# Two mixture-of-experts layers with a shared expert around multi-head attention

A Trainium2 kernel in raw Bass, and a series of changes to it. Each change is traced through the code, then its result is given.

Raw per-engine programs run two mixture-of-experts layers, f = 0 and f = 1, with an attention phase between them, and the residual stays in SBUF as `m.X`. In each layer the PE, ACT and DVE run 24 pairs of routed tiles in `tiles`, plus a shared expert in four steps: `gate_up`, a Silu, `shared_mul`, a high/low split in `shared_hi` and `shared_lo`, `down` and `shared_add`. Routed rows land in SBUF by DMA, and `combine_block` adds them to `m.X`; SP stores each half batch of the second layer. Eight PSUM banks and a few SBUF regions, among them `m.hT`, `m.hT2` and `m.xT`, are reused between these uses. Only counting semaphores such as `h`, `h_lo`, `dn`, `x_add` and `comb1` order the engines.

## The inputs

The reference program's inputs, by name, type and shape:

~~~text
L0_attn_x: float32 [4, 512, 256]
L0_attn_wq_codes: float32 [256, 2048]
L0_attn_wq_scales: float32 [8, 2048]
L0_attn_bq: float32 [2048]
L0_attn_wk_codes: float32 [256, 2048]
L0_attn_wk_scales: float32 [8, 2048]
L0_attn_bk: float32 [2048]
L0_attn_wv_codes: float32 [256, 2048]
L0_attn_wv_scales: float32 [8, 2048]
L0_attn_bv: float32 [2048]
L0_attn_wo_codes: float32 [2048, 256]
L0_attn_wo_scales: float32 [64, 256]
L0_attn_bo: float32 [256]
L0_ffn_router_w: float32 [16, 256]
L0_ffn_gate_w: float32 [16, 256, 128]
L0_ffn_up_w: float32 [16, 256, 128]
L0_ffn_down_w: float32 [16, 128, 256]
L0_ffn_shared_gate_w: float32 [256, 256]
L0_ffn_shared_up_w: float32 [256, 256]
L0_ffn_shared_down_w: float32 [256, 256]
~~~

## The kernel

This version passes the check below. Parts that the changes do not touch are left out, as marked.

~~~python
from contextlib import ExitStack
import concourse.bass as bass
from concourse import mybir
P = 128
F32 = mybir.dt.float32
F32R = mybir.dt.float32r
BF16 = mybir.dt.bfloat16
F16 = mybir.dt.float16
I32 = mybir.dt.int32
U32 = mybir.dt.uint32
ALU = mybir.AluOpType
ACT = mybir.ActivationFunctionType
AX_X = mybir.AxisListType.X
SP_ENGINE = mybir.EngineType.SP
PE_ENGINE = mybir.EngineType.PE
POOL_ENGINE = mybir.EngineType.Pool
B, S, D = 4, 512, 256
NTOK = B * S
NT = NTOK // P
KT = D // P
H, HD = 16, 128
QB = S // P
NE, TOPK, FE, FS = 16, 2, 128, 256
HG = 4
NG = H // HG
UNITS = B * H
LN_EPS = 1e-5
ROOT_SEED = float(0x5F3759DF)
SM_SCALE = float(HD) ** -0.5
P_SCALE = 2.0 ** 15
RUNS = 3
SEG = RUNS * NE
REGION = NTOK + P
SPARE = NE * REGION
XROWS = SPARE + P
FILL = P * NE // P
NR = 48
NPAIR = NR // 2
W_SH = KT * 2 * FS + (FS // P) * D
W_EX = KT * 2 * FE + D
CH = W_EX
SH_CHUNKS = W_SH // CH
NCHUNK = SH_CHUNKS + NE
STAGES = 4
RESULTS = 3
EARLY = (1, 2)
FIRST_PRE = 3
SECOND_PRE = 9
PART = 2 * HD
PARTS_G = 4 * HG
C_ID, C_IOTA, C_S = 0, 128, 144
C_T = C_S + SEG + 1
C_FILL = C_T + 2
C_ROW = C_FILL + 2
WORDS = NR // 4
C_NEED = C_ROW + NPAIR + WORDS
C_N = C_NEED + NPAIR
GROUPS = (1, 3) + 5 * (4,)
FIRST_RUN = 4
assert ((QB - 1) * S * TOPK - NE * (P - 1)) / P > 2 * FIRST_RUN - 1
MOST = 20
assert ((QB - 1) * S * TOPK + NE * (P - 1)) // P <= 2 * MOST
BLANKS = -(-(NR - 2 * FIRST_RUN) * P // REGION)
COMBINE_AT = {21: (0, 1, 2), 22: (3, 4, 5), 23: (6, 7)}
SLOW_FROM = 9
O_XT = 0
O_SH = O_XT + 2 * KT * NTOK
O_Z = O_SH + 2 * W_SH
O_SMALL = O_Z + NE * 2 * W_EX
O_T1 = O_Z + 25600
R_WORDS = O_SMALL + 3072
Y_WORDS = NT * D
O_PM = Y_WORDS
O_RAW = O_PM + QB * S
WORK = O_RAW + 3 * CH
def wait(eng, sem, value):
    if value > 0:
        eng.wait_ge(sem, value)
class Carver:
    def __init__(self, tensor, start=0):
        self.t, self.at = tensor, start
    def cut(self, words):
        a = self.t[:, self.at:self.at + words]
        self.at += words
        return a
class Steps:
    def __init__(self, eng, sem):
        self.eng, self.sem, self.n = eng, sem, 0
    def did(self, ins):
        ins.then_inc(self.sem, 1)
        self.n += 1
    def settle(self):
        self.eng.wait_ge(self.sem, self.n)
    def link(self, ins):
        self.did(ins)
        self.settle()
class Views:
    pass
SEMAPHORES = (
# ... lines 100 to 110 left out
def build(nc, t):
    with ExitStack() as ctx:
        def sb(name, shape, dt=F32):
            return ctx.enter_context(nc.sbuf_tensor(name, shape, dt))
        m = Views()
        m.X = sb("X", [P, NT, D])
        with nc.sbuf_tensor("under_sh", [P, O_SH], F32), \
             nc.sbuf_tensor("turned0", [P, 2, 2, 2, QB, P], F16) as turned0, \
             nc.sbuf_tensor("under_1", [P, O_T1 - O_SH - QB * S], F32), \
             nc.sbuf_tensor("turned1", [P, 2, 2, 2, QB, P], F16) as turned1:
            m.turned = (turned0, turned1)
        R = sb("R", [P, R_WORDS], F32R)
# ... lines 123 to 153 left out
        m.bank = [ctx.enter_context(nc.psum_tensor(f"bank{i}", [P, 512], F32)) for i in range(8)]
        m.xs_dram = [nc.dram_tensor(f"xs_dram{f}", (XROWS, D), F32, kind="Internal").ap() for f in range(2)]
        m.xs_words = [xs.rearrange("n (d w) -> (n d) w", w=1) for xs in m.xs_dram]
        m.y_tiles = nc.dram_tensor("y_tiles", (NR * P, D), F32, kind="Internal").ap()
        m.sh_dram = nc.dram_tensor("sh_dram", (P, 2 * W_SH), F32, kind="Internal").ap()
        m.w_dram = nc.dram_tensor("w_dram", (NE, P, 2 * W_EX), F32, kind="Internal").ap()
# ... lines 160 to 164 left out
        c = Carver(R, O_SMALL)
        m.hT = c.cut(2 * 2 * S).rearrange("p (j l n) -> p j l n", j=2, l=2)
        c = Carver(R, O_SMALL)
        m.xsT = c.cut(2 * 2 * 2 * KT * P).rearrange("p (b l j n) -> p b l j n", b=2, l=2, j=2)
# ... lines 169 to 176 left out
        m.oT = c.cut(2 * S).rearrange("p (l n) -> p l n", l=2)
        assert c.at == O_T1 and O_T1 + QB * S <= R_WORDS and QB * S <= 2 * W_SH
        Yw = work[:, 0:Y_WORDS]
        m.rows = Yw.rearrange("p (t d) -> p t d", t=NT)
# ... lines 181 to 197 left out
        assert CH <= 4 * D
        m.sg_first = Pw[:, 4 * D:4 * D + 2 * S].rearrange("p (j n) -> p j n", j=2)
        c = Carver(Pw)
        m.dnb = c.cut(RESULTS * 2 * D).rearrange("p (b n) -> p b n", b=RESULTS)
        m.hr = c.cut(4 * P).rearrange("p (b j n) -> p b j n", b=2, j=2)
        Rw = work[:, O_RAW:WORK]
        m.stg = [Rw[:, i * CH:(i + 1) * CH] for i in range(3)] + [Pw[:, 0:CH]]
        c = Carver(Rw, 3 * CH - 3 * QB * NE)
        m.lg_sb = c.cut(2 * QB * NE)
        m.rk_sb = c.cut(QB * NE)
        m.hT2 = m.xT[:, :, :, 0:S].rearrange("p l j n -> p j l n")
        m.raw = Rw[:, 0:2 * 4 * PART].rearrange("p (c b n) -> p c b n", c=2, b=4)
        s = {}
        def sem(name):
            s[name] = ctx.enter_context(nc.semaphore(name if len(name) > 2 else f"a_{name}"))
            return s[name]
        for name in SEMAPHORES:
            sem(name)
        m.x_in = [sem(f"x_in{i}") for i in range(QB)]
        m.staged = [sem(f"staged{i}") for i in range(STAGES)]
        m.xs_in = [sem(f"xs_in{i}") for i in range(NT // 2)]
        m.put = [sem(f"put{i}") for i in range(RESULTS)]
        m.y_first = [sem(f"y_first{i}") for i in range(B)]
        m.y_in = [sem(f"y_in{i}") for i in range(B)]
        m.raw_in = [sem(f"raw_in{i}") for i in range(4)]
# ... lines 223 to 225 left out
        def _(sp):
            sync_program(nc, sp, t, m, s)
        @block.gpsimd
        def _(pool):
            pool_program(nc, pool, m, s)
        @block.scalar
        def _(act):
            act_program(nc, act, t, m, s)
        @block.vector
        def _(dve):
            dve_program(nc, dve, m, s)
        @block.tensor
        def _(pe):
            pe_program(nc, pe, m, s)
XS_F = 32 * (NR // NT)
PUT_F = 16 * (NPAIR // RESULTS)
STORE_AT = 11
PART_AT = {13: 0, 15: 1, 17: 2, 19: 3}
COUNT = (2 * QB * NE, 2 * QB * NE + NT * NE)
TABLE = (COUNT[1], COUNT[1] + NPAIR + WORDS)
def chunk_place(m, c):
    if c < SH_CHUNKS:
        return [m.Wsh[:, l, c * CH:(c + 1) * CH] for l in range(2)]
    return [m.We[:, c - SH_CHUNKS, l, :] for l in range(2)]
def shared_banks(f, step):
    return (6, 0) if f == 0 and step < EARLY[0] else (0, 6)
def shared_place(m, f, k):
    if k < 2 * EARLY[f]:
        return m.sg_first[:, k % 2].rearrange("p (i d) -> p i d", i=2)
    return m.sg_later[:, k % 2]
def turned_h(m, f, step):
    return m.hT2 if (f, step) == (1, 1) else m.hT
LANDING = {(0, 0): 0, (0, 2): 2, (0, 3): 3, (1, 0): 0, (1, 1): 1}
def landing(m, f, b, k, i):
    if (f, b) in LANDING:
        q, half = LANDING[f, b], i % 2
        at = q * S + half * D
        return m.xT[:, k, i // 2, at:at + D].bitcast(F32)
    if (f, b) == (1, B - 1):
        return m.yx[:, k, i, :]
    return m.yb[:, 0, k, i, :]
def s_bank(m, qb):
    return m.bank[2 + qb]
def halves(a):
    return a.rearrange("p (i d) -> p i d", i=2)
def batch_of(u):
    return (u // HG) % B
def group_of(u):
    return u // (HG * B)
LATE = {2: ("Ta", 1, 0), 3: ("V", 4), 4: ("V", 6), 6: ("Ta", 2, 0), 7: ("V", 8), 8: ("V", 10),
        10: ("Ta", 3, 0), 11: ("V", 12), 12: ("V", 14),
        55: ("V", 58), 56: ("T1", 0, 0), 57: ("L1", 0), 58: ("V", 61), 59: ("V", 63), 60: ("T1", 1, 0),
        61: ("L1", 1), 63: ("T1", 2, 0)}
END = {2: ("Ta", 1, 1), 3: ("V", 5), 4: ("V", 7), 6: ("Ta", 2, 1), 7: ("V", 9), 8: ("V", 11),
# ... lines 280 to 283 left out
PERIODS = UNITS + 2
COMBINE = {2: (2, 0), 3: (2, 1), 6: (3, 0), 7: (3, 1)}
STATS = {0: ("a", 1), 4: ("a", 2), 8: ("a", 3), 54: ("1", 0), 58: ("1", 1)}
STATS_END = {61: ("1", 2)}
CHOOSE = {57: 0, 61: 1}
CHOSEN = {59: 0, 62: 1}
RSTD = {u + 1: x for u, x in list(STATS.items()) + list(STATS_END.items())}
def weight_work():
    work = {1: [("o", 0, 0)], 2: [("o", 0, 1)], 3: [("o", 0, 2)], 4: [("o", 0, 3)]}
    for g in range(1, NG):
        first = 16 * g
        for hh in range(HG):
            at = 4 + hh // 2 if g == 1 else first - 8 + hh // 2
            work.setdefault(at, []).append(("v", g, hh))
        for hh in range(HG):
            work.setdefault(first - HG + hh, []).extend([("q", g, hh), ("k", g, hh)])
        for hh in range(HG):
            work.setdefault(first + max(0, hh - 1), []).append(("o", g, hh))
    return work
WEIGHTS_AT = weight_work()
FETCH_LAST = {1: (0, 1, 2), 2: (3, 4, 5), 3: (6, 7)}
BIAS_O = {18: (0,), 19: (1, 2), 20: (3,)}
PRESPLIT = {21: 0, 22: 1, 23: 2, 26: 3, 27: 4, 33: 5, 34: 6, 35: 7, 36: 8, 37: 9, 38: 10, 39: 11, 42: 12, 43: 13,
            49: 14, 50: 15}
assert sorted(PRESPLIT.values()) == list(range(NE))
EMPTY_FROM = 3
def part_of(kind, g, hh):
    return g * PARTS_G + {"v": hh, "q": HG + 2 * hh, "k": HG + 2 * hh + 1, "o": 3 * HG + hh}[kind]
def whole_block(m, u, l, kb):
    return m.turned[u % 2][:, :, :, l, kb, :]
def whole_into(m, l, kb):
    return m.PT[:, l, kb, :].rearrange("p (h q n) -> p h q n", h=2, q=2)
def sync_program(nc, sp, t, m, s):
    def x_load(q):
        sp.dma_start(m.X[:, QB * q:QB * q + QB, :], t["x"][q * S:(q + 1) * S, :]
                     .rearrange("(p t) d -> p t d", p=P)).then_inc(m.x_in[q], 16)
    def chunk(c):
        wait(sp, s["w_lo"], c - STAGES + 1)
        sp.dma_start(m.stg[c % STAGES], t["ffn_w"][:, c * CH:(c + 1) * CH]).then_inc(m.staged[c % STAGES], 16)
# ... lines 323 to 334 left out
    def empty_spare():
        sp.dma_start(m.xs_dram[1][SPARE:XROWS, :], t["empty"][:, 0:D]).then_inc(s["empty"], 16)
# ... lines 337 to 349 left out
    def part(n):
        b = n % 4
        wait(sp, s["wprep"], n - 3)
        sp.dma_start(m.raw[:, :, b, :], t["parts"][n].rearrange("p (c n) -> p c n", c=2)).then_inc(m.raw_in[b], 16)
    def tile_loads(f):
        sp.wait_ge(s[f"toff{f}"], 1)
        sp.wait_ge(s["scat0"], 16 * TOPK * (NT - QB) * (f + 1))
        done = 0
        for group in GROUPS:
            if done == FIRST_RUN:
                sp.wait_ge(s["scat_3"], 16 * TOPK * QB * (f + 1))
                sp.wait_ge(s["empty"], 32 if f else 16)
                sp.wait_ge(s[f"fill{f}"], 16)
            _, words = nc.values_load_multi_w_load_instructions(
# ... lines 364 to 380 left out
    def presplit(e):
        wait(sp, s["pre_mul"], 2 * (e - 1))
        sp.dma_start(m.pre_raw[:, e % 2, :], t["ffn_w"][:, W_SH + e * W_EX:W_SH + (e + 1) * W_EX])\
            .then_inc(s["pre_in"], 16)
    def presplit_out(e):
        sp.wait_ge(s["pre_mul"], 2 * (e + 1))
        sp.dma_start(m.w_dram[e], m.pre_w.rearrange("p l n -> p (l n)")).then_inc(s["pre_out"], 16)
# ... lines 388 to 396 left out
    def expert(e):
        sp.dma_start(m.We[:, e].bitcast(F32).rearrange("p l n -> p (l n)"), m.w_dram[e]).then_inc(s["e_in"], 16)
    sp.wait_ge(s["dn"], 2 * QB)
    sp.wait_ge(s["sh_out"], 16)
    for u in range(UNITS):
        flip(u, 0)
        flip(u, 1)
        if u in PRESPLIT:
            presplit_out(PRESPLIT[u])
        for kind, g, hh in WEIGHTS_AT.get(u + 1, ()):
            part(part_of(kind, g, hh))
        if u == 11:
# ... lines 409 to 438 left out
    sp.wait_ge(s["o"], UNITS)
    for e in (13, 14, 15, 5, 6, 7):
        expert(e)
    sp.wait_ge(s["y"], UNITS - 1)
    expert(10)
    sp.wait_ge(s["y"], UNITS)
    expert(11)
    tile_loads(1)
    for b in range(B):
        out_v = t["out"][b * S:(b + 1) * S, :].rearrange("(p t) d -> p t d", p=P)
        for h in range(2):
            sp.wait_ge(s["comb1"], 2 * b + h + 1)
            if b == B - 1:
                sp.wait_ge(s["x_add"], 4 * QB - 1 + h)
            n = QB * b + 2 * h
            sp.dma_start(out_v[:, 2 * h:2 * h + 2, :], m.X[:, n:n + 2, :]).then_inc(s["out"], 16)
    sp.wait_ge(s["out"], 2 * 16 * B)
def pool_program(nc, pool, m, s):
    rows_of = lambda q: m.rows[:, QB * q:QB * q + QB, :]
    def to_experts(f, q, k):
        for i in range(QB):
            n = QB * q + i
            nc.gpsimd.indirect_dma_start(
                out=m.xs_dram[f], out_offset=bass.IndirectOffsetOnAxis(ap=m.pos[:, k, n:n + 1], axis=0),
                in_=rows_of(q)[:, i, :], in_offset=None).then_inc(s["scat0" if q < QB - 1 else "scat_3"], 16)
    def fetch(f, b, j):
        k, i = j // QB, j % QB
# ... lines 466 to 497 left out
    def scaled(kind, g, hh):
        n = part_of(kind, g, hh)
        pool.wait_ge(m.raw_in[n % 4], 16 * (n // 4 + 1))
        codes, scales = m.raw[:, 0, n % 4, :], m.raw[:, 1, n % 4, :]
        if kind == "q":
            st.link(nc.gpsimd.tensor_scalar(scales, scales, SM_SCALE, None, ALU.mult))
        st.link(nc.gpsimd.tensor_tensor(codes, codes, scales, ALU.mult))
    def halved(kind, g, hh):
# ... lines 506 to 510 left out
        else:
            hi, lo = (m.Wh[:, hh, "qko".index(kind), l, :] for l in range(2))
            src = codes
            if g > 0:
                pool.wait_ge(s["y" if kind == "o" else kind], 16 * g - 3 + hh)
        st.link(nc.gpsimd.tensor_copy(hi, src))
        nc.gpsimd.tensor_tensor(lo, src, hi.bitcast(F32), ALU.subtract).then_inc(s["wprep"], 1)
    def weights(kind, g, hh):
        scaled(kind, g, hh)
        halved(kind, g, hh)
    def cast(u, l, kb):
        nc.gpsimd.tensor_copy(whole_into(m, l, kb), whole_block(m, u, l, kb)).then_inc(s["cast_pool"], 1)
# ... lines 523 to 574 left out
    def place(q, k, i):
        n = QB * q + i
        nc.gpsimd.indirect_dma_start(
            out=m.xs_dram[1], out_offset=bass.IndirectOffsetOnAxis(ap=m.pos[:, k, n:n + 1], axis=0),
            in_=rows_of(q)[:, i, :], in_offset=None).then_inc(s["scat0" if q < QB - 1 else "scat_3"], 16)
    def scatters(q, js):
        for j in js:
            place(q, j // QB, j % QB)
    for t in range(1, UNITS + 1):
# ... lines 584 to 591 left out
        for b in BIAS_O.get(t, ()):
# ... lines 593 to 595 left out
            xb = m.X[:, QB * b:QB * b + QB, :]
            nc.gpsimd.tensor_tensor(xb, xb, m.bo.unsqueeze(1).broadcast_to([P, QB, D]), ALU.add).then_inc(s["bo"], 1)
        if t in PRESPLIT:
            presplit(PRESPLIT[t])
# ... lines 600 to 652 left out
def act_program(nc, act, t, m, s):
# ... lines 654 to 669 left out
    def xt_hi(ph, q, kt, bk):
        act.wait_ge(s[f"xt{ph}"], KT * q + kt + 1)
        if ph == "a" and q in (2, 3):
            act.wait_ge(s["comb0"], q + 1)
        nc.scalar.activation(m.xT[:, 0, kt, q * S:(q + 1) * S], bank[bk][:], ACT.Copy).then_inc(s[f"xt_hi{ph}"], 1)
    rows_of = lambda q: m.rows[:, QB * q:QB * q + QB, :]
    split = iter(range(NCHUNK))
    def split_hi(count):
        for _, c in zip(range(count), split):
            act.wait_ge(m.staged[c % STAGES], 16 * (c // STAGES + 1))
            nc.scalar.activation(chunk_place(m, c)[0], m.stg[c % STAGES], ACT.Copy).then_inc(s["w_hi"], 1)
    def shared(f, k):
        act.wait_ge(s["gu"], 2 * QB * f + k + 1)
        wait(act, s["h_lo"], 2 * QB * f + k - 1)
        nc.scalar.activation(shared_place(m, f, k), halves(bank[4 + k % 2][:]), ACT.Silu).then_inc(s["silu"], 1)
    def shared_hi(f, k):
        act.wait_ge(s["h"], 2 * QB * f + k + 1)
        wait(act, s["dn"], 2 * QB * f + 2 * (k // 2))
        nc.scalar.activation(halves(turned_h(m, f, k // 2)[:, k % 2, 0, :]), shared_place(m, f, k), ACT.Copy).then_inc(s["h_hi"], 1)
    def tiles(f):
        for p in range(-1, NPAIR + 2):
            if p + 1 < NPAIR:
                b = (p + 1) % 2
                act.wait_ge(s["r_xt"], NPAIR * f + p + 2)
                wait(act, s["r_gu"], NPAIR * f + p)
                nc.scalar.activation(m.xsT[:, b, 0].rearrange("p j n -> p (j n)"), bank[b][:], ACT.Copy)\
                    .then_inc(s["r_xhi"], 1)
            if f == 1 and p == -1:
                shared_hi(1, 2)
                shared_hi(1, 3)
            if 0 <= p < NPAIR:
                b = p % 2
                act.wait_ge(s["r_gu"], NPAIR * f + p + 1)
                wait(act, s["r_ht"], NPAIR * f + p - 1)
                if f == 1 and p == 0:
                    act.wait_ge(s["h_lo"], 2 * QB + 4)
                gate = bank[2 + b][:].rearrange("p (j n) -> p j n", j=2)[:, :, 0:FE]
                nc.scalar.activation(m.hr[:, b], gate, ACT.Silu).then_inc(s["r_silu"], 1)
            if 0 <= p - 1 < NPAIR:
                b = (p - 1) % 2
                act.wait_ge(s["r_ht"], NPAIR * f + p)
                wait(act, s["r_dn"], NPAIR * f + p - 2)
                nc.scalar.activation(m.hrT[:, b, 0, :], bank[4 + b][:, 0:2 * P], ACT.Copy)\
                    .then_inc(s["r_hhi"], 1)
            if 0 <= p - 2:
                b = (p - 2) % RESULTS
                act.wait_ge(s["r_dn"], NPAIR * f + p - 1)
                wait(act, m.put[b], PUT_F * f + 16 * ((p - 2) // RESULTS))
                nc.scalar.activation(m.dnb[:, b], bank[6 + p % 2][:], ACT.Copy).then_inc(s["r_ev"], 1)
    def choice_weights(f):
        act.wait_ge(s[f"hot{f}"], QB)
        nc.scalar.activation(m.dl[:, 1, :], m.dl[:, 0, :], ACT.Exp).then_inc(s["e2"], 1)
    def xt_his(ph, q, bk):
        for kt in range(KT):
            xt_hi(ph, q, kt, bk + kt)
# ... lines 725 to 771 left out
    def v_hi(n, bk=0):
        act.wait_ge(s["v"], n + 1)
        wait(act, s["o"], 4 * (n // 4) - 4)
        nc.scalar.activation(m.V[:, n // 4 % 2, 0, n % 4, :], bank[bk][:], ACT.Copy).then_inc(s["v_hi"], 1)
# ... lines 776 to 781 left out
    def exp_(u, qb):
        act.wait_ge(s["max"], 4 * u + (qb + 1))
        wait(act, s["rsum"], 2 * (u - 1) + qb // 2 + 1)
        nc.scalar.activation(s_bank(m, qb)[:], s_bank(m, qb)[:], ACT.Exp, bias=m.mx[:, qb:qb + 1], scale=1.0,
                             accum_out=m.sm[:, qb:qb + 1]).then_inc(s["exp"], 1)
    def scaled(u, half):
        done = 4 * u + 2 * half + 2
        pair = slice(2 * half, 2 * half + 2)
        act.wait_ge(s["exp"], done)
        nc.scalar.activation(m.sm[:, pair], m.sm[:, pair], ACT.Copy, scale=1.0 / P_SCALE).then_inc(s["sums"], 1)
    def p_a(u, qb):
        act.wait_ge(s["rsum"], 2 * u + qb // 2 + 1)
        wait(act, m.flipped[qb // 2], 16 * u)
        nc.scalar.activation(m.planes[:, qb, 0, :], s_bank(m, qb)[:], ACT.Copy, scale=m.ri[:, qb:qb + 1])\
            .then_inc(s["p_a"], 1)
# ... lines 797 to 883 left out
def dve_program(nc, dve, m, s):
# ... lines 885 to 888 left out
    def block_statistics(q, i):
        st.did(v_.bn_stats(m.stats[:, i, :], X[:, QB * q + i, :]))
    def statistics(ph, q):
        for i in range(QB):
            block_statistics(q, i)
        all_blocks(q)
    def all_blocks(q):
        st.settle()
        for i in range(QB):
            st.did(v_.bn_aggr(m.mv[:, QB * q + i, :], m.stats[:, i, :]))
        st.settle()
    def variance(ph, q):
        v_.tensor_scalar(m.ln[:, q % 2, 0, :], m.mv[:, QB * q:QB * q + QB, 1], LN_EPS, None, ALU.add)\
            .then_inc(s[f"ve{ph}"], 1)
    lnact = [0]
    def rstd(ph, q):
# ... lines 905 to 912 left out
        v_.scalar_tensor_tensor(out=m.rstd[:, 1, tiles], in0=m.mv[:, tiles, 0], scalar=-1.0,
                                in1=m.rstd[:, 0, tiles], op0=ALU.mult, op1=ALU.mult).then_inc(s[f"rstd{ph}"], 1)
    def rstd_step(u, step):
        if u not in RSTD:
            return
# ... lines 918 to 946 left out
    def normalize(ph, q, dst, tiles):
        for i in tiles:
            n = QB * q + i
            v_.tensor_scalar(dst[:, i, :], X[:, n, :], m.mv[:, n, 0:1], m.rstd[:, 0, n:n + 1],
                             ALU.subtract, ALU.mult).then_inc(s[f"xn_dve{ph}"], 1)
    def xt_lo(ph, q, kt, bk):
        dve.wait_ge(s[f"xt_hi{ph}"], KT * q + kt + 1)
        part = m.xT[:, :, kt, q * S:(q + 1) * S]
        v_.tensor_tensor(part[:, 1], bank[bk][:], part[:, 0].bitcast(F32), ALU.subtract)\
            .then_inc(s[f"xt_lo{ph}"], 1)
    split = iter(range(NCHUNK))
    def split_lo(count):
        for _, c in zip(range(count), split):
            hi, lo = chunk_place(m, c)
            dve.wait_ge(s["w_hi"], c + 1)
            v_.tensor_tensor(lo, m.stg[c % STAGES], hi.bitcast(F32), ALU.subtract).then_inc(s["w_lo"], 1)
    iota = m.iota.unsqueeze(1).unsqueeze(1).broadcast_to([P, TOPK, QB, NE])
    def choose(f, q, L):
        best_two(f, q, L)
        marked(f, q)
# ... lines 967 to 998 left out
    def counted(f, cnt):
        dve.wait_ge(s["cnt"], f + 1)
        for q in (2, 3):
            st.did(v_.reduce_sum(count[:, q, :], cnt[:, 0:QB * (q + 1), :].rearrange("p t e -> p e t"), AX_X))
        st.settle()
    def counted_first(cnt):
        for q in range(2):
            st.did(v_.reduce_sum(count[:, q, :], cnt[:, 0:QB * (q + 1), :].rearrange("p t e -> p e t"), AX_X))
# ... lines 1007 to 1021 left out
    def needs(f):
# ... lines 1023 to 1039 left out
        st.link(v_.reduce_sum(stores, flat[:, 0:B * NPAIR].rearrange("p (n j) -> p n j", n=B * RESULTS), AX_X))
        v_.tensor_scalar(m.need[:], stores[0:1, :], 16.0, float(PUT_F * f), ALU.mult, ALU.add).then_inc(s["need"], 1)
    def in_tiles(f, k, q):
        tokens = slice(QB * q, QB * q + QB)
        if f == 0:
            dve.wait_ge(s["pos0"], QB)
        else:
            dve.wait_ge(s["posp"], 2)
            dve.wait_ge(s["pos1"], 2)
        st.settle()
        over = m.hot[:].rearrange("p a b c d -> p (a b c d)")[:, 0:QB * SEG].rearrange("p (t e) -> p t e", e=SEG)
        st.link(v_.tensor_tensor(over, m.pos[:, k, tokens].unsqueeze(2).broadcast_to([P, QB, SEG]),
                                 m.begin[:, 0:SEG].unsqueeze(1).broadcast_to([P, QB, SEG]), ALU.is_ge))
        st.link(v_.tensor_tensor(over, over, m.shift[:].unsqueeze(1).broadcast_to([P, QB, SEG]), ALU.mult))
        st.link(v_.reduce_sum(m.skipped, over, AX_X))
        v_.tensor_tensor(m.gpos[:, k, tokens], m.pos[:, k, tokens], m.skipped, ALU.add).then_inc(s["gpos"], 1)
    def tables(f):
        past, off = m.tt[:, 0:1], m.tt[:, 1:2]
        st.did(v_.tensor_copy(m.upto[:, 0], count[:, 2]))
        st.link(v_.tensor_scalar(m.upto[:, 1:3], count[:, 2:4], float(P - 1), None, ALU.add))
        st.link(v_.tensor_scalar(m.upto, m.upto, 7, None, ALU.logical_shift_right))
        st.did(v_.scalar_tensor_tensor(out=by_run(m.begin[:, 0:SEG])[:, 1:RUNS], in0=m.upto[:, 0:RUNS - 1], scalar=float(P),
                                       in1=base.unsqueeze(1).broadcast_to([P, RUNS - 1, NE]), op0=ALU.mult, op1=ALU.add))
        st.did(v_.tensor_copy(length[:, 0:NE], m.upto[:, 0]))
        st.link(v_.tensor_tensor(by_run(length)[:, 1:RUNS], m.upto[:, 1:RUNS], m.upto[:, 0:RUNS - 1], ALU.subtract))
        st.did(v_.tensor_tensor_scan(cum, m.one[:, 0:SEG], length, 0.0, ALU.mult, ALU.add))
        st.link(v_.tensor_tensor(ahead, m.begin[:, 1:SEG + 1], m.begin[:, 0:SEG], ALU.subtract))
        st.link(v_.scalar_tensor_tensor(out=ahead, in0=length, scalar=float(-P), in1=ahead, op0=ALU.mult, op1=ALU.add))
        st.link(v_.tensor_scalar(m.shift, cum, c1[:, C_T:C_T + 1], None, ALU.is_le))
        st.did(v_.reduce_sum(past, m.shift, AX_X))
        st.link(v_.tensor_tensor(ahead, m.shift, ahead, ALU.mult))
        st.link(v_.reduce_sum(m.tt[:, 3:4], ahead, AX_X))
        v_.tensor_scalar(off, m.tt[:, 3:4], c1[:, C_T + 1:C_T + 2], float(SPARE), ALU.add, ALU.min)\
            .then_inc(s["tt"], 1)
    def tables_row(f):
        dve.wait_ge(s["row"], f + 1)
        at = TABLE[0]
        v_.tensor_copy(m.toff[:], bank[2][0:1, at:at + NPAIR]).then_inc(s[f"toff{f}"], 1)
        v_.tensor_copy(m.words[:], bank[2][0:1, at + NPAIR:TABLE[1]]).then_inc(s[f"toff{f}"], 1)
    def choice_weights(f):
        e2, a = m.dl[:, 1, :], m.dl[:, 2, :]
        dve.wait_ge(s["e2"], f + 1)
        st.link(v_.tensor_scalar(a, e2, 2.0, 2.0, ALU.mult, ALU.add))
        st.link(v_.reciprocal(m.wt[:, 0, :], a))
        st.link(v_.tensor_tensor(m.wt[:, 1, :], m.wt[:, 0, :], e2, ALU.mult))
    def shared_h(f, k):
        shared_mul(f, k)
        shared_lo(f, k)
    def shared_mul(f, k):
        dve.wait_ge(s["silu"], 2 * QB * f + k + 1)
        sg = shared_place(m, f, k)
        v_.tensor_tensor(sg, halves(bank[shared_banks(f, k // 2)[0] + k % 2][:]), sg, ALU.mult).then_inc(s["h"], 1)
    def shared_lo(f, k):
        j, sg = k % 2, shared_place(m, f, k)
        dve.wait_ge(s["h_hi"], 2 * QB * f + k + 1)
        v_.tensor_tensor(halves(turned_h(m, f, k // 2)[:, j, 1, :]), sg, halves(turned_h(m, f, k // 2)[:, j, 0, :].bitcast(F32)), ALU.subtract)\
            .then_inc(s["h_lo"], 1)
    def shared_add(f, step):
        for i in range(2):
            dve.wait_ge(s["dn"], 2 * QB * f + 2 * step + i + 1)
            x2 = X[:, QB * step + 2 * i:QB * step + 2 * i + 2, :].rearrange("p t d -> p (t d)")
            v_.scalar_tensor_tensor(out=x2, in0=bank[shared_banks(f, step)[1] + i][:], scalar=0.5, in1=x2, op0=ALU.mult, op1=ALU.add)\
                .then_inc(s["x_add"], 1)
    def tiles(f):
        for p in range(-1, NPAIR + 1):
            if p + 1 < NPAIR:
                b = (p + 1) % 2
                dve.wait_ge(s["r_xhi"], NPAIR * f + p + 2)
                v_.tensor_tensor(m.xsT[:, b, 1].rearrange("p j n -> p (j n)"), bank[b][:],
                                 m.xsT[:, b, 0].rearrange("p j n -> p (j n)").bitcast(F32), ALU.subtract)\
                    .then_inc(s["r_xlo"], 1)
            if f == 1 and p == -1:
                shared_lo(1, 2)
                shared_lo(1, 3)
            if f == 1 and p == 1:
                shared_add(1, 1)
            if 0 <= p < NPAIR:
                b = p % 2
                dve.wait_ge(s["r_silu"], NPAIR * f + p + 1)
                up = bank[2 + b][:].rearrange("p (j n) -> p j n", j=2)[:, :, FE:2 * FE]
                v_.tensor_tensor(m.hr[:, b], up, m.hr[:, b], ALU.mult).then_inc(s["r_h"], 1)
            if p == 0:
                shifts()
            if p == 1:
                needs(f)
            if p - 2 in range(B * TOPK):
                in_tiles(f, p % TOPK, (p - 2) // TOPK)
            if p == B * TOPK + 2:
                choice_weights(f)
            if 0 <= p - 1:
                b = (p - 1) % 2
                dve.wait_ge(s["r_hhi"], NPAIR * f + p)
                v_.tensor_tensor(m.hrT[:, b, 1, :], bank[4 + b][:, 0:2 * P], m.hrT[:, b, 0, :].bitcast(F32),
                                 ALU.subtract).then_inc(s["r_hlo"], 1)
            for j in COMBINE_AT.get(p, ()):
                combine_block(f, 0, j // QB, j % QB)
    def combine_block(f, b, k, i):
        if i == 0:
            dve.wait_ge((m.y_first, m.y_in)[k][b], 16 * QB * (f + 1))
            if k == 0 and (f, b) != (1, B - 1):
                dve.wait_ge(s["x_add"], 2 * QB * f + 2 * (b + 1))
            st.settle()
        n = QB * b + i
        ins = v_.scalar_tensor_tensor(out=X[:, n, :], in0=landing(m, f, b, k, i), scalar=m.wt[:, k, n:n + 1],
                                      in1=X[:, n, :], op0=ALU.mult, op1=ALU.add)
        if f == 1 and k == 1 and i % 2 == 1:
            ins.then_inc(s["comb1"], 1)
        elif f == 0 and k == 1 and i == QB - 1:
            ins.then_inc(s["comb0"], 1)
        else:
            st.did(ins)
    def combine_half(f, b, k):
        for i in range(QB):
            combine_block(f, b, k, i)
    def combined(b):
        dve.wait_ge(s["comb0"], b + 1)
        st.settle()
    def xt_los(ph, q, bk):
        for kt in range(KT):
            xt_lo(ph, q, kt, bk + kt)
# ... lines 1160 to 1162 left out
    CNT = te3(bank[2][:, COUNT[0]:COUNT[1]])
# ... lines 1164 to 1238 left out
    def v_lo(n, bk=0):
        dve.wait_ge(s["v_hi"], n + 1)
        par = n // 4 % 2
        v_.tensor_tensor(m.V[:, par, 1, n % 4, :], bank[bk][:], m.V[:, par, 0, n % 4, :].bitcast(F32), ALU.subtract)\
            .then_inc(s["v_lo"], 1)
# ... lines 1244 to 1249 left out
    def max_(u, qb):
        dve.wait_ge(s["s"], 4 * u + (qb + 1))
        wait(dve, s["exp"], 4 * u + qb - 3)
        v_.reduce_max(m.mx[:, qb:qb + 1], s_bank(m, qb)[:], AX_X, negate=True).then_inc(s["max"], 1)
# ... lines 1254 to 1260 left out
    def p_b(u, qb):
        dve.wait_ge(s["p_a"], 4 * u + (qb + 1))
        wait(dve, m.flipped[qb // 2], 16 * u)
        v_.scalar_tensor_tensor(out=m.planes[:, qb, 1, :], in0=s_bank(m, qb)[:], scalar=m.ri[:, qb:qb + 1],
                                in1=m.planes[:, qb, 0, :], op0=ALU.mult, op1=ALU.subtract).then_inc(s["p_b"], 1)
# ... lines 1266 to 1295 left out
    def turned_end(u):
        return u in END and END[u][0] in ("Ta", "T1")
# ... lines 1298 to 1332 left out
    for u in range(1, PERIODS):
# ... lines 1334 to 1358 left out
        if u < UNITS:
# ... lines 1360 to 1366 left out
            between(u, 3)
        if 5 <= u < UNITS and u % 4 == 1:
            y_add(u // 4 - 1)
        if u in STATS_END:
            ph, q = STATS_END[u]
            dve.wait_ge(s["y_add"], 13 + q)
            st.settle()
            statistics(ph, q)
            variance(ph, q)
# ... lines 1376 to 1379 left out
    dve.wait_ge(s["y_add"], UNITS // 4)
    st.settle()
    statistics("1", 3)
    variance("1", 3)
# ... lines 1384 to 1390 left out
    positions(1, 3, K0)
    counted(1, CNT)
    tables(1)
    tables_row(1)
    behind()
    counted_first(CNT)
    shared_lo(1, 0)
    shared_lo(1, 1)
    shared_mul(1, 2)
    shared_mul(1, 3)
    shared_add(1, 0)
    tiles(1)
    shared_h(1, 4)
    combine_half(1, 1, 0)
    shared_h(1, 5)
    combine_half(1, 1, 1)
    shared_h(1, 6)
    shared_add(1, 2)
    combine_half(1, 2, 0)
    shared_h(1, 7)
    combine_half(1, 2, 1)
    combine_half(1, 3, 0)
    combine_half(1, 3, 1)
    dve.wait_ge(s["comb1"], 2 * B)
    st.settle()
    shared_add(1, 3)
def product(nc, out, pairs, first=True):
    n = len(pairs)
    for i, (ah, al, bh, bl) in enumerate(pairs):
        nc.tensor.matmul(out, ah, bh, start=(i == 0 and first), stop=False)
        nc.tensor.matmul(out, ah, bl, start=False, stop=False)
        last = nc.tensor.matmul(out, al, bh, start=False, stop=(i == n - 1))
    return last
def pe_program(nc, pe, m, s):
    bank, xT, ident = m.bank, m.xT, m.ident
    def transposed(ph, q, kt, bk, src):
        for i in range(QB):
            last = nc.tensor.transpose(bank[bk][:, i * P:(i + 1) * P], src[:, i, kt * P:(kt + 1) * P], ident)
        last.then_inc(s[f"xt{ph}"], 1)
    rows_of = lambda q: m.rows[:, QB * q:QB * q + QB, :]
    xna = lambda b: m.xna[:, b % 2]
    def logits(f, q, out):
        n = 2 * NE
        for kt in range(KT):
            pe.wait_ge(s[f"xt_lo{f}"], KT * q + kt + 1)
            both, hi = m.rw[:, kt].rearrange("p l e -> p (l e)"), m.rw[:, kt, 0, :]
            for i in range(QB):
# ... lines 1438 to 1441 left out
                if kt > 0:
                    last = nc.tensor.matmul(out[:, i * n:(i + 1) * n], xT[:, 0, kt, tok], both, start=False,
                                            stop=i == QB - 1)
        last.then_inc(s[f"lg{f}"], 1)
    def ranks(f, q, out):
        pe.wait_ge(s[f"hot{f}"], q + 1)
# ... lines 1448 to 1456 left out
    def counts(f, out):
        nc.tensor.matmul(out, m.one[:], m.A[:].rearrange("p t e -> p (t e)")[:, NE:(NT + 1) * NE], start=True, stop=True)\
            .then_inc(s["cnt"], 1)
    def tables_row(f):
        pe.wait_ge(s["tt"], f + 1)
        at, row = TABLE[0], m.cst[:, C_ROW:C_ROW + NPAIR + WORDS]
        nc.tensor.matmul(bank[2][0:1, at:at + NPAIR], m.tt[:, 1:2], row[:, 0:NPAIR], start=True, stop=True)
        nc.tensor.matmul(bank[2][0:1, at + NPAIR:TABLE[1]], m.tt[:, 0:1], row[:, NPAIR:], start=True, stop=True)\
            .then_inc(s["row"], 1)
    Wg = [m.Wsh[:, l, 0:W_SH - 2 * D].rearrange("p (k g n) -> p k g n", k=KT, g=2) for l in range(2)]
    Wd = [m.Wsh[:, l, W_SH - 2 * D:W_SH].rearrange("p (j n) -> p j n", j=2) for l in range(2)]
    def gate_up(f, k):
        step, j = k // 2, k % 2
        wait(pe, s["h"], 2 * QB * f + k - 1)
        tok = slice(step * S, (step + 1) * S)
        for g, out in ((0, bank[4 + j]), (1, bank[shared_banks(f, step)[0] + j])):
            last = product(nc, out[:], [(Wg[0][:, kt, g, j * P:(j + 1) * P], Wg[1][:, kt, g, j * P:(j + 1) * P],
                                         xT[:, 0, kt, tok], xT[:, 1, kt, tok]) for kt in range(KT)])
        last.then_inc(s["gu"], 1)
    def down(f, step):
        pe.wait_ge(s["h_lo"], 2 * QB * f + step * 2 + 2)
        h_ = turned_h(m, f, step)
        for i in range(2):
            wait(pe, s["x_add"], 2 * QB * f + 2 * (step - 1) + i + 1)
            for qb in (2 * i, 2 * i + 1):
                tok = slice(qb * P, (qb + 1) * P)
                last = product(nc, bank[shared_banks(f, step)[1] + i][:, (qb % 2) * D:(qb % 2 + 1) * D],
                               [(h_[:, j, 0, tok], h_[:, j, 1, tok], Wd[0][:, j, :], Wd[1][:, j, :])
                                for j in range(2)])
            last.then_inc(s["dn"], 1)
    def tile_words(f):
        pe.wait_ge(s[f"toff{f}"], 2)
        _, word = nc.values_load_multi_w_load_instructions(
            m.words[0:1, :], engines=[PE_ENGINE], min_val=0, max_val=(1 << 24) - 1,
            skip_runtime_bounds_check_because="only six-bit fields masked to an expert's number are used")
        return word
    def tiles(f, word):
        def expert(tile):
            return pe.snap((word[tile // 4] >> (6 * (tile % 4))) & (NE - 1), min_val=0, max_val=NE - 1)
        for p in range(-1, NPAIR + 2):
            if p + 1 < NPAIR:
                b = (p + 1) % 2
                wait(pe, s["r_xlo"], NPAIR * f + p)
                if f == 1 and p < 1:
                    pe.wait_ge(s["h"], 2 * QB + p + 4)
                pe.wait_ge(m.xs_in[(p + 1) % (NT // 2)], XS_F * f + 32 * ((p + 1) // (NT // 2) + 1))
                for j in range(2):
                    i = 2 * (p + 1) + j
                    for kt in range(KT):
                        at = (j * KT + kt) * P
                        last = nc.tensor.transpose(bank[b][:, at:at + P], m.rows[:, i % NT, kt * P:(kt + 1) * P], ident)
                last.then_inc(s["r_xt"], 1)
            if 0 <= p < NPAIR:
                b = p % 2
                es = [expert(2 * p + j) for j in range(2)]
                if f == 0:
                    pe.wait_ge(s["w_lo"], NCHUNK)
                elif p == 0:
                    pe.wait_ge(s["e_in"], 16 * NE)
                pe.wait_ge(s["r_xlo"], NPAIR * f + p + 1)
                wait(pe, s["r_h"], NPAIR * f + p - 1)
                for j in range(2):
                    gu = [[m.We[:, bass.ds(es[j], 1), l, kt * 2 * FE:(kt + 1) * 2 * FE].rearrange("p a n -> p (a n)")
                           for l in range(2)] for kt in range(KT)]
                    last = product(nc, bank[2 + b][:, j * 2 * FE:(j + 1) * 2 * FE],
                                   [(m.xsT[:, b, 0, j, kt * P:(kt + 1) * P], m.xsT[:, b, 1, j, kt * P:(kt + 1) * P],
                                     gu[kt][0], gu[kt][1]) for kt in range(KT)])
                last.then_inc(s["r_gu"], 1)
                if f == 1 and p == 0:
                    down(1, 1)
            if 0 <= p - 1 < NPAIR:
                b = (p - 1) % 2
                pe.wait_ge(s["r_h"], NPAIR * f + p)
                wait(pe, s["r_hlo"], NPAIR * f + p - 2)
                for j in range(2):
                    last = nc.tensor.transpose(bank[4 + b][:, j * P:(j + 1) * P], m.hr[:, b, j, :], ident)
                last.then_inc(s["r_ht"], 1)
            if 0 <= p - 2:
                b = p % 2
                es = [expert(2 * (p - 2) + j) for j in range(2)]
                pe.wait_ge(s["r_hlo"], NPAIR * f + p - 1)
                if f == 1 and p == 2:
                    pe.wait_ge(s["x_add"], 2 * QB + 2 * EARLY[1])
                wait(pe, s["r_ev"], NPAIR * f + p - 3)
                for j in range(2):
                    dw = [m.We[:, bass.ds(es[j], 1), l, KT * 2 * FE:W_EX].rearrange("p a n -> p (a n)")
                          for l in range(2)]
                    last = product(nc, bank[6 + b][:, j * D:(j + 1) * D],
                                   [(m.hrT[:, b, 0, j * P:(j + 1) * P], m.hrT[:, b, 1, j * P:(j + 1) * P],
                                     dw[0], dw[1])])
                last.then_inc(s["r_dn"], 1)
    pe.wait_ge(s["cst_in"], 32)
    L0, K0 = bank[2][:, 0:2 * QB * NE], bank[3][:, 0:QB * NE]
    CNT = bank[2][:, COUNT[0]:COUNT[1]]
# ... lines 1551 to 1556 left out
    def first_logits(q):
        wait(pe, s["l_read0"], q)
        logits(0, q, L0)
    def first_ranks(q):
        wait(pe, s["pos0"], q)
        ranks(0, q, K0)
# ... lines 1563 to 1583 left out
    word = tile_words(0)
    pe.wait_ge(s["x_add"], 2 * EARLY[0])
    tiles(0, word)
    gate_up(0, 2)
# ... lines 1588 to 1670 left out
    def prepared(u):
        pe.wait_ge(s["wprep"], part_of("k", group_of(u), u % HG) + 1)
        if group_of(u) == 0:
            pe.wait_ge(s["xt_loa"], KT * (batch_of(u) + 1))
# ... lines 1675 to 1689 left out
    proj(1, 1, 0, "k")
    pe.wait_ge(s["x_add"], 2 * QB)
    v_block(2, 6)
    v_block(3, 7)
    held = [("K", 1)]
    def in_bank_0(event):
        read(held[0])
        extra(event, 0)
        held[0] = event
# ... lines 1699 to 1732 left out
    pe.wait_ge(s["sh_in"], 16)
    gate_up(1, 0)
    gate_up(1, 1)
    pe.wait_ge(s["xn_act1"], 2)
    pe.wait_ge(s["xn_dve1"], 2)
# ... lines 1738 to 1741 left out
    ranks(1, 3, K0)
    pe.wait_ge(s["l_read1"], QB)
    counts(1, CNT)
    gate_up(1, 2)
    tables_row(1)
    gate_up(1, 3)
    pe.wait_ge(s["y_add"], UNITS // 4)
    down(1, 0)
    word = tile_words(1)
    tiles(1, word)
    gate_up(1, 4)
    gate_up(1, 5)
    pe.wait_ge(s["r_ev"], 2 * NPAIR)
    gate_up(1, 6)
    down(1, 2)
    gate_up(1, 7)
    down(1, 3)
def _constants(np):
    c = np.zeros((P, C_N), np.float32)
    c[:, C_ID:C_ID + P] = np.eye(P)
    c[:, C_IOTA:C_IOTA + NE] = np.arange(NE)
    c[:, C_S:C_S + NE] = REGION * np.arange(NE)
    c[:, C_S + SEG] = SPARE
    c[:, C_NEED:C_NEED + NPAIR] = 2 * np.arange(NPAIR).reshape(-1, RESULTS).T.reshape(-1)
    tile = np.arange(NR)
    c[:, C_T] = np.arange(P)
    c[:, C_T + 1] = P * np.arange(P)
    c[:, C_FILL] = np.arange(P) // 8
    c[:, C_FILL + 1] = REGION * (np.arange(P) // 8) + FILL * (np.arange(P) % 8)
    c[tile, C_ROW + tile // 2] = np.where(tile % 2 == 0, 1 / P, 512 / P)
    c[tile, C_ROW + NPAIR + tile // 4] = 64.0 ** (tile % 4)
    return c
def kernel(**inputs):
    import numpy as np
# ... lines 1776 to 1781 left out
    def rows(x):
        return x.reshape(-1, P, x.shape[-1]).transpose(1, 0, 2)
    shared = [np.concatenate([rows(f["shared_gate_w"]), rows(f["shared_up_w"])], -1).reshape(P, -1),
              rows(f["shared_down_w"]).reshape(P, -1)]
    experts = [np.concatenate([np.concatenate([rows(f["gate_w"][e]), rows(f["up_w"][e])], -1).reshape(P, -1),
                               f["down_w"][e]], -1) for e in range(NE)]
    def part(kind, h):
        cd, sc = w[f"w{kind}_codes"], w[f"w{kind}_scales"]
        if kind == "o":
            return cd[h * P:(h + 1) * P], sc[4 * h:4 * h + 4]
        return (rows(cd[:, h * HD:(h + 1) * HD]).reshape(P, -1),
                sc[:, h * HD:(h + 1) * HD].reshape(KT, 4, HD).transpose(1, 0, 2).reshape(4, -1))
    parts = []
# ... lines 1795 to 1811 left out
    t = {k: nc.dram_tensor(f"in_{k}", v.shape, _mybir.dt.from_np(v.dtype), kind="ExternalInput").ap()
         for k, v in arrays.items()}
    t["out"] = nc.dram_tensor("out_x", (NTOK, D), _mybir.dt.float32, kind="ExternalOutput").ap()
# ... lines 1815 to 1818 left out
~~~

## The check

Each version is built for the chip and then run in the instruction-level simulator with its race detector on. The run must end, and the outputs must be finite and agree with the reference within bounds. A version can fail by a data race (a PSUM bank conflict among them), a semaphore race, a deadlock, NaN or inf, wrong values, a read of memory that it has not written, or a refusal by the build. The simulator fills memory that was never written with NaN and refuses most reads of bytes that still belong to an earlier tile.

## Change 1, to the kernel above

~~~diff
--- before.py
+++ after.py
@@ -249,12 +249,18 @@
     return [m.We[:, c - SH_CHUNKS, l, :] for l in range(2)]
 def shared_banks(f, step):
     return (6, 0) if f == 0 and step < EARLY[0] else (0, 6)
+def gate_bank(f, k):
+    return {(1, 6): 2, (1, 7): 4}.get((f, k), 4 + k % 2)
+def up_bank(f, k):
+    return {(1, 6): 3, (1, 7): 0}.get((f, k), shared_banks(f, k // 2)[0] + k % 2)
+def down_bank(f, step, i):
+    return (5, 1)[i] if (f, step) == (1, 3) else shared_banks(f, step)[1] + i
 def shared_place(m, f, k):
     if k < 2 * EARLY[f]:
         return m.sg_first[:, k % 2].rearrange("p (i d) -> p i d", i=2)
     return m.sg_later[:, k % 2]
 def turned_h(m, f, step):
-    return m.hT2 if (f, step) == (1, 1) else m.hT
+    return m.hT2 if (f, step) in ((1, 1), (1, 3)) else m.hT
 LANDING = {(0, 0): 0, (0, 2): 2, (0, 3): 3, (1, 0): 0, (1, 1): 1}
 def landing(m, f, b, k, i):
     if (f, b) in LANDING:
@@ -448,8 +454,8 @@
         out_v = t["out"][b * S:(b + 1) * S, :].rearrange("(p t) d -> p t d", p=P)
         for h in range(2):
             sp.wait_ge(s["comb1"], 2 * b + h + 1)
-            if b == B - 1:
-                sp.wait_ge(s["x_add"], 4 * QB - 1 + h)
+            if b >= 2:
+                sp.wait_ge(s["x_add"], 2 * QB + 2 * b + h + 1)
             n = QB * b + 2 * h
             sp.dma_start(out_v[:, 2 * h:2 * h + 2, :], m.X[:, n:n + 2, :]).then_inc(s["out"], 16)
     sp.wait_ge(s["out"], 2 * 16 * B)
@@ -681,10 +687,14 @@
     def shared(f, k):
         act.wait_ge(s["gu"], 2 * QB * f + k + 1)
         wait(act, s["h_lo"], 2 * QB * f + k - 1)
-        nc.scalar.activation(shared_place(m, f, k), halves(bank[4 + k % 2][:]), ACT.Silu).then_inc(s["silu"], 1)
+        nc.scalar.activation(shared_place(m, f, k), halves(bank[gate_bank(f, k)][:]), ACT.Silu).then_inc(s["silu"], 1)
     def shared_hi(f, k):
         act.wait_ge(s["h"], 2 * QB * f + k + 1)
-        wait(act, s["dn"], 2 * QB * f + 2 * (k // 2))
+        if (f, k // 2) == (1, 3):
+            act.wait_ge(s["comb1"], 2)
+            act.wait_ge(s["dn"], 2 * QB + 4)
+        else:
+            wait(act, s["dn"], 2 * QB * f + 2 * (k // 2))
         nc.scalar.activation(halves(turned_h(m, f, k // 2)[:, k % 2, 0, :]), shared_place(m, f, k), ACT.Copy).then_inc(s["h_hi"], 1)
     def tiles(f):
         for p in range(-1, NPAIR + 2):
@@ -1088,7 +1098,7 @@
     def shared_mul(f, k):
         dve.wait_ge(s["silu"], 2 * QB * f + k + 1)
         sg = shared_place(m, f, k)
-        v_.tensor_tensor(sg, halves(bank[shared_banks(f, k // 2)[0] + k % 2][:]), sg, ALU.mult).then_inc(s["h"], 1)
+        v_.tensor_tensor(sg, halves(bank[up_bank(f, k)][:]), sg, ALU.mult).then_inc(s["h"], 1)
     def shared_lo(f, k):
         j, sg = k % 2, shared_place(m, f, k)
         dve.wait_ge(s["h_hi"], 2 * QB * f + k + 1)
@@ -1098,7 +1108,7 @@
         for i in range(2):
             dve.wait_ge(s["dn"], 2 * QB * f + 2 * step + i + 1)
             x2 = X[:, QB * step + 2 * i:QB * step + 2 * i + 2, :].rearrange("p t d -> p (t d)")
-            v_.scalar_tensor_tensor(out=x2, in0=bank[shared_banks(f, step)[1] + i][:], scalar=0.5, in1=x2, op0=ALU.mult, op1=ALU.add)\
+            v_.scalar_tensor_tensor(out=x2, in0=bank[down_bank(f, step, i)][:], scalar=0.5, in1=x2, op0=ALU.mult, op1=ALU.add)\
                 .then_inc(s["x_add"], 1)
     def tiles(f):
         for p in range(-1, NPAIR + 1):
@@ -1136,7 +1146,7 @@
     def combine_block(f, b, k, i):
         if i == 0:
             dve.wait_ge((m.y_first, m.y_in)[k][b], 16 * QB * (f + 1))
-            if k == 0 and (f, b) != (1, B - 1):
+            if k == 0 and (f, b) not in ((1, 2), (1, 3)):
                 dve.wait_ge(s["x_add"], 2 * QB * f + 2 * (b + 1))
             st.settle()
         n = QB * b + i
@@ -1400,15 +1410,17 @@
     shared_mul(1, 3)
     shared_add(1, 0)
     tiles(1)
+    combine_half(1, 1, 0)
+    combine_half(1, 1, 1)
     shared_h(1, 4)
-    combine_half(1, 1, 0)
     shared_h(1, 5)
-    combine_half(1, 1, 1)
+    combine_half(1, 2, 0)
     shared_h(1, 6)
+    combine_half(1, 2, 1)
+    shared_h(1, 7)
+    dve.wait_ge(s["comb1"], 2 * 3)
+    st.settle()
     shared_add(1, 2)
-    combine_half(1, 2, 0)
-    shared_h(1, 7)
-    combine_half(1, 2, 1)
     combine_half(1, 3, 0)
     combine_half(1, 3, 1)
     dve.wait_ge(s["comb1"], 2 * B)
@@ -1467,9 +1479,12 @@
     Wd = [m.Wsh[:, l, W_SH - 2 * D:W_SH].rearrange("p (j n) -> p j n", j=2) for l in range(2)]
     def gate_up(f, k):
         step, j = k // 2, k % 2
-        wait(pe, s["h"], 2 * QB * f + k - 1)
+        if (f, k) == (1, 7):
+            pe.wait_ge(s["h"], 2 * QB + 5)
+        elif (f, k) != (1, 6):
+            wait(pe, s["h"], 2 * QB * f + k - 1)
         tok = slice(step * S, (step + 1) * S)
-        for g, out in ((0, bank[4 + j]), (1, bank[shared_banks(f, step)[0] + j])):
+        for g, out in ((0, bank[gate_bank(f, k)]), (1, bank[up_bank(f, k)])):
             last = product(nc, out[:], [(Wg[0][:, kt, g, j * P:(j + 1) * P], Wg[1][:, kt, g, j * P:(j + 1) * P],
                                          xT[:, 0, kt, tok], xT[:, 1, kt, tok]) for kt in range(KT)])
         last.then_inc(s["gu"], 1)
~~~

The change gives the last shared-expert steps of the second layer their own PSUM banks and `hT2`, runs the DVE's batch 2 combines before `shared_add(1, 2)`, and adjusts the waits. Two things are to be checked: whether `shared_hi` writes `hT2` only after `down(1, 1)` and the batch 0 combines have read those bytes, and whether `gate_up` and `down` overwrite only banks whose readers have finished.

`m.hT2` is `m.xT[:, :, :, 0:S]`, and `LANDING` puts batch 0 of the second layer in the same columns. The new branch of `shared_hi` waits for `comb1` at 2, which `combine_block(1, 0, 1, i)` reaches at i = 3, and for `dn` at 2 * QB + 4 = 12, which the second half of `down(1, 1)` supplies. Both readers are done before the write.

`gate_up(1, 6)` writes banks 2 and 3, and the PE's `tiles(1)` has already waited for `r_h` at 48. `gate_up(1, 7)` writes banks 4 and 0 after `h` at 13, when `shared_mul(1, 4)` has read bank 0 behind the Silu of bank 4. `down(1, 3)` writes behind `x_add` at 13 and 14. Nothing unread is overwritten.

`down` still writes `bank[shared_banks(f, step)[1] + i]`, so `down(1, 3)` fills banks 6 and 7. `shared_add(1, 3)` reads `down_bank`: banks 5 and 1. `gate_up(1, 5)` wrote those last, with raw gate and up products. The `dn` waits pass, and half of those products goes into batch 3 of `m.X` instead of the down product.

Verdict: it gives wrong values.

Result: the version gave wrong values.

~~~text
output 0 (4, 512, 256): relative error 7.997e-02 (under 2e-2 is asked for); farthest at (3, 148, 4): -5.1708831787109375 for -8.399003982543945
~~~

## Change 2, to the kernel above

~~~diff
--- before.py
+++ after.py
@@ -254,7 +254,7 @@
         return m.sg_first[:, k % 2].rearrange("p (i d) -> p i d", i=2)
     return m.sg_later[:, k % 2]
 def turned_h(m, f, step):
-    return m.hT2 if (f, step) == (1, 1) else m.hT
+    return m.hT2 if (f, step) in ((1, 1), (1, 3)) else m.hT
 LANDING = {(0, 0): 0, (0, 2): 2, (0, 3): 3, (1, 0): 0, (1, 1): 1}
 def landing(m, f, b, k, i):
     if (f, b) in LANDING:
~~~

The change makes `turned_h` return `m.hT2` instead of `m.hT` for step 3 of the second layer. Two things are to be checked: whether the batch 0 combines have finished reading their landing in `m.xT` before `shared_hi(1, 6)` writes there, and whether `down(1, 1)` has finished reading `hT2` by the `dn` count on which `shared_hi` waits.

`LANDING` maps `(1, 0)` to 0, so the batch 0 combines read columns 0 to 511 of `m.xT`, the bytes of `m.hT2`. `COMBINE_AT` puts all eight blocks at p = 21, 22 and 23 of the DVE's `tiles(1)`. `shared_hi(1, 6)` waits for `h` at 8 + 6 + 1 = 15. `shared_mul(1, 6)` makes that increment, and it is issued after `tiles(1)` and both batch 1 halves. The Trainium skill's page on PSUM states that VectorE's queue is strict FIFO, so the eight reads come before the increment. Each half also waited for its landing count of 16 * QB * 2 = 128, so no landing DMA is still writing there.

`shared_hi(1, 6)` further waits for `dn` at 8 + 2 * 3 = 14. `down(1, 0)` brings `dn` to 10, `down(1, 1)` to 12 and `down(1, 2)` to 14, so `down(1, 1)` finished reading `hT2` two counts earlier. `shared_hi`, `shared_lo` and `down` all take the buffer from `turned_h`, so step 3 is written and read in one place.

Verdict: it passes the check.

Result: the version passed the check.

## Change 3, to the kernel above

This one passes the check and is taken as given; later changes start from it.

~~~diff
--- before.py
+++ after.py
@@ -249,6 +249,12 @@
     return [m.We[:, c - SH_CHUNKS, l, :] for l in range(2)]
 def shared_banks(f, step):
     return (6, 0) if f == 0 and step < EARLY[0] else (0, 6)
+def gate_bank(f, k):
+    return {(1, 6): 2, (1, 7): 4}.get((f, k), 4 + k % 2)
+def up_bank(f, k):
+    return {(1, 6): 3, (1, 7): 0}.get((f, k), shared_banks(f, k // 2)[0] + k % 2)
+def down_bank(f, step, i):
+    return (5, 1)[i] if (f, step) == (1, 3) else shared_banks(f, step)[1] + i
 def shared_place(m, f, k):
     if k < 2 * EARLY[f]:
         return m.sg_first[:, k % 2].rearrange("p (i d) -> p i d", i=2)
~~~

## Change 4, on top of change 3

~~~diff
--- before.py
+++ after.py
@@ -207,6 +207,8 @@
         m.rk_sb = c.cut(QB * NE)
         m.hT2 = m.xT[:, :, :, 0:S].rearrange("p l j n -> p j l n")
         m.raw = Rw[:, 0:2 * 4 * PART].rearrange("p (c b n) -> p c b n", c=2, b=4)
+        m.peaks = m.raw[:, 1, 0, :]
+        m.peak = m.raw[:, 1, 1, 0:4]
         s = {}
         def sem(name):
             s[name] = ctx.enter_context(nc.semaphore(name if len(name) > 2 else f"a_{name}"))
@@ -260,7 +262,7 @@
         return m.sg_first[:, k % 2].rearrange("p (i d) -> p i d", i=2)
     return m.sg_later[:, k % 2]
 def turned_h(m, f, step):
-    return m.hT2 if (f, step) == (1, 1) else m.hT
+    return m.hT2 if (f, step) in ((1, 1), (1, 3)) else m.hT
 LANDING = {(0, 0): 0, (0, 2): 2, (0, 3): 3, (1, 0): 0, (1, 1): 1}
 def landing(m, f, b, k, i):
     if (f, b) in LANDING:
~~~

The change adds two views of `m.raw`, `m.peaks` and `m.peak`, and makes `turned_h` return `m.hT2` for step 3 of the second layer. Two things are to be checked: whether the new views are valid slices that alter no existing name or access, and whether all earlier readers of `m.xT[:, :, :, 0:S]` have finished before `shared_hi(1, 6)` writes `hT2`.

`m.raw` is rearranged to two planes, four slots and PART = 256 words. `m.raw[:, 1, 0, :]` takes 256 words and `m.raw[:, 1, 1, 0:4]` takes four, both within those bounds. `Views` is an empty class, so the two lines set attributes and issue no instruction. `part` and `scaled` go on indexing `m.raw`, whose binding is unchanged.

Columns 0 to 511 of `m.xT` are read on the PE by `gate_up(1, 0)` and `gate_up(1, 1)`, then as `hT2` by `down(1, 1)`. `shared_hi(1, 6)` waits for `dn` at 8 + 6 = 14, the last increment of `down(1, 2)`, behind all three; the Trainium skill's page on PSUM says matmuls complete in program order.

On the DVE the batch 0 combines read their landing there, at p = 21 to 23 of `tiles(1)`. `shared_hi(1, 6)` waits for `h` at 15, from `shared_mul(1, 6)`, which the DVE's strict FIFO puts after `tiles(1)`. All these readers are finished, and `shared_hi`, `shared_lo` and `down` all take step 3 from `turned_h`.

Verdict: it passes the check.

Result: the version passed the check.
